# Pool-queue rescheduling of the expert-output scatters: prologue, per-turn order and tail, with a small filler operation

A Trainium2 kernel in raw Bass, reviewed for correctness before it was run.

## The reference

~~~python
import numpy as np
import jax
import jax.numpy as jnp
def _softmax(x, axis=-1):
    return jax.nn.softmax(x, axis=axis)
def _gelu(x):
    return jax.nn.gelu(x, approximate=True)
def _silu(x):
    return jax.nn.silu(x)
def _sigmoid(x):
    return jax.nn.sigmoid(x)
def _layernorm(x, axis=-1, eps=1e-05):
    m = jnp.mean(x, axis=axis, keepdims=True)
    v = jnp.var(x, axis=axis, keepdims=True)
    return (x - m) / jnp.sqrt(v + eps)
def _scatter_add(tgt, idx, src, axis=0):
    return tgt.at[idx].add(src)
def _segment_sum(src, seg, n):
    return jax.ops.segment_sum(src, seg, n)
kernel_name = 'mk_prb_d1_jaxref_r4_d49618'
def setup_inputs(seed: int=0):
    np.random.seed(seed)
    _w = jnp.asarray
    def _L0_attn_setup():
        import jax, jax.numpy as jnp
        import numpy as np
        D_MODEL, D_STATE, D_CONV = (256, 16, 4)
        BATCH, SEQ = (4, 512)
        LN_EPS = 1e-05
        def _causal_depthwise_conv(x_btd, conv_w, conv_b):
            x_bdt = jnp.transpose(x_btd, (0, 2, 1))
            y = jax.lax.conv_general_dilated(x_bdt, conv_w, window_strides=(1,), padding=[(D_CONV - 1, 0)], dimension_numbers=('NCH', 'OIH', 'NCH'), feature_group_count=D_MODEL)
            y = y + conv_b[None, :, None]
            return jnp.transpose(y, (0, 2, 1))
        def _mamba_forward(x, W_in, b_in, conv_w, conv_b, W_bc, b_bc, W_dt, b_dt, A_log, D, W_out, b_out, ln_g, ln_b):
            B_, T, _ = x.shape
            proj = x @ W_in + b_in
            x_ssm, x_gate = jnp.split(proj, 2, axis=-1)
            x_conv = jax.nn.silu(_causal_depthwise_conv(x_ssm, conv_w, conv_b))
            BC = x_conv @ W_bc + b_bc
            Bm, Cm = jnp.split(BC, 2, axis=-1)
            dt = jax.nn.softplus(x_conv @ W_dt + b_dt)
            A = -jnp.exp(A_log)
            def step(h, inp):
                xt, dtt, Bt, Ct = inp
                dA = jnp.exp(dtt[:, :, None] * A)
                h = h * dA + (dtt * xt)[:, :, None] * Bt[:, None, :]
                y = jnp.einsum('bdn,bn->bd', h, Ct) + xt * D
                return (h, y)
            h0 = jnp.zeros((B_, D_MODEL, D_STATE), x.dtype)
            xs = (jnp.swapaxes(x_conv, 0, 1), jnp.swapaxes(dt, 0, 1), jnp.swapaxes(Bm, 0, 1), jnp.swapaxes(Cm, 0, 1))
            _, ys = jax.lax.scan(step, h0, xs)
            y = jnp.swapaxes(ys, 0, 1)
            y = y * jax.nn.silu(x_gate)
            out = y @ W_out + b_out
            res = out + x
            mu = jnp.mean(res, axis=-1, keepdims=True)
            var = jnp.var(res, axis=-1, keepdims=True)
            return (res - mu) * jax.lax.rsqrt(var + LN_EPS) * ln_g + ln_b
        key = jax.random.key(seed)
        ks = jax.random.split(key, 16)
        s_in = 1.0 / np.sqrt(D_MODEL)
        inp = {'x': jax.random.normal(ks[0], (BATCH, SEQ, D_MODEL), dtype=jnp.float32), 'W_in': jax.random.normal(ks[1], (D_MODEL, 2 * D_MODEL), dtype=jnp.float32) * s_in, 'b_in': jnp.zeros((2 * D_MODEL,), jnp.float32), 'conv_w': jax.random.normal(ks[2], (D_MODEL, 1, D_CONV), dtype=jnp.float32) * 0.5, 'conv_b': jnp.zeros((D_MODEL,), jnp.float32), 'W_bc': jax.random.normal(ks[3], (D_MODEL, 2 * D_STATE), dtype=jnp.float32) * s_in, 'b_bc': jnp.zeros((2 * D_STATE,), jnp.float32), 'W_dt': jax.random.normal(ks[4], (D_MODEL, D_MODEL), dtype=jnp.float32) * s_in, 'b_dt': jnp.zeros((D_MODEL,), jnp.float32), 'A_log': jax.random.normal(ks[5], (D_MODEL, D_STATE), dtype=jnp.float32), 'D': jnp.ones((D_MODEL,), jnp.float32), 'W_out': jax.random.normal(ks[6], (D_MODEL, D_MODEL), dtype=jnp.float32) * s_in, 'b_out': jnp.zeros((D_MODEL,), jnp.float32), 'ln_g': jnp.ones((D_MODEL,), jnp.float32), 'ln_b': jnp.zeros((D_MODEL,), jnp.float32)}
        return inp
    _L0_attn_in = _L0_attn_setup()
    def _L0_ffn_setup():
        import jax, jax.numpy as jnp
        import numpy as np
        DIM = 256
        E = 8
        K = 2
        EPS = 1e-05
        def _ln(x, g, b):
            mu = jnp.mean(x, axis=-1, keepdims=True)
            var = jnp.mean(jnp.square(x - mu), axis=-1, keepdims=True)
            return (x - mu) * jax.lax.rsqrt(var + EPS) * g + b
        key = jax.random.key(seed)
        ks = jax.random.split(key, 8)
        H = 2 * DIM
        s_in = 1.0 / np.sqrt(DIM)
        s_h = 1.0 / np.sqrt(H)
        return {'x': jax.random.normal(ks[0], (2, 512, DIM), dtype=jnp.float32), 'gate_w': jax.random.uniform(ks[1], (DIM, E), minval=-s_in, maxval=s_in, dtype=jnp.float32), 'w1': jax.random.uniform(ks[2], (E, DIM, H), minval=-s_in, maxval=s_in, dtype=jnp.float32), 'b1': jax.random.uniform(ks[3], (E, H), minval=-s_in, maxval=s_in, dtype=jnp.float32), 'ln1_g': jnp.ones((E, H), dtype=jnp.float32), 'ln1_b': jnp.zeros((E, H), dtype=jnp.float32), 'w2': jax.random.uniform(ks[4], (E, H, DIM), minval=-s_h, maxval=s_h, dtype=jnp.float32), 'b2': jax.random.uniform(ks[5], (E, DIM), minval=-s_h, maxval=s_h, dtype=jnp.float32), 'ln_g': jnp.ones((DIM,), dtype=jnp.float32), 'ln_b': jnp.zeros((DIM,), dtype=jnp.float32)}
    _L0_ffn_in = _L0_ffn_setup()
    _d = {'L0_attn_x': _L0_attn_in['x'], 'L0_attn_W_in': _L0_attn_in['W_in'], 'L0_attn_b_in': _L0_attn_in['b_in'], 'L0_attn_conv_w': _L0_attn_in['conv_w'], 'L0_attn_conv_b': _L0_attn_in['conv_b'], 'L0_attn_W_bc': _L0_attn_in['W_bc'], 'L0_attn_b_bc': _L0_attn_in['b_bc'], 'L0_attn_W_dt': _L0_attn_in['W_dt'], 'L0_attn_b_dt': _L0_attn_in['b_dt'], 'L0_attn_A_log': _L0_attn_in['A_log'], 'L0_attn_D': _L0_attn_in['D'], 'L0_attn_W_out': _L0_attn_in['W_out'], 'L0_attn_b_out': _L0_attn_in['b_out'], 'L0_attn_ln_g': _L0_attn_in['ln_g'], 'L0_attn_ln_b': _L0_attn_in['ln_b'], 'L0_ffn_gate_w': _L0_ffn_in['gate_w'], 'L0_ffn_w1': _L0_ffn_in['w1'], 'L0_ffn_b1': _L0_ffn_in['b1'], 'L0_ffn_ln1_g': _L0_ffn_in['ln1_g'], 'L0_ffn_ln1_b': _L0_ffn_in['ln1_b'], 'L0_ffn_w2': _L0_ffn_in['w2'], 'L0_ffn_b2': _L0_ffn_in['b2'], 'L0_ffn_ln_g': _L0_ffn_in['ln_g'], 'L0_ffn_ln_b': _L0_ffn_in['ln_b']}
    _x0 = _d['L0_attn_x']
    _d['L0_attn_x'] = jax.random.normal(jax.random.fold_in(jax.random.key(seed), 1), (8, 1024, 256), dtype=_x0.dtype)
    del _x0
    return _d
def reference(L0_attn_x, L0_attn_W_in, L0_attn_b_in, L0_attn_conv_w, L0_attn_conv_b, L0_attn_W_bc, L0_attn_b_bc, L0_attn_W_dt, L0_attn_b_dt, L0_attn_A_log, L0_attn_D, L0_attn_W_out, L0_attn_b_out, L0_attn_ln_g, L0_attn_ln_b, L0_ffn_gate_w, L0_ffn_w1, L0_ffn_b1, L0_ffn_ln1_g, L0_ffn_ln1_b, L0_ffn_w2, L0_ffn_b2, L0_ffn_ln_g, L0_ffn_ln_b):
    def _L0_attn_ref(x, W_in, b_in, conv_w, conv_b, W_bc, b_bc, W_dt, b_dt, A_log, D, W_out, b_out, ln_g, ln_b):
        import jax, jax.numpy as jnp
        import numpy as np
        D_MODEL, D_STATE, D_CONV = (256, 16, 4)
        BATCH, SEQ = (4, 512)
        LN_EPS = 1e-05
        def _causal_depthwise_conv(x_btd, conv_w, conv_b):
            x_bdt = jnp.transpose(x_btd, (0, 2, 1))
            y = jax.lax.conv_general_dilated(x_bdt, conv_w, window_strides=(1,), padding=[(D_CONV - 1, 0)], dimension_numbers=('NCH', 'OIH', 'NCH'), feature_group_count=D_MODEL)
            y = y + conv_b[None, :, None]
            return jnp.transpose(y, (0, 2, 1))
        def _mamba_forward(x, W_in, b_in, conv_w, conv_b, W_bc, b_bc, W_dt, b_dt, A_log, D, W_out, b_out, ln_g, ln_b):
            B_, T, _ = x.shape
            proj = x @ W_in + b_in
            x_ssm, x_gate = jnp.split(proj, 2, axis=-1)
            x_conv = jax.nn.silu(_causal_depthwise_conv(x_ssm, conv_w, conv_b))
            BC = x_conv @ W_bc + b_bc
            Bm, Cm = jnp.split(BC, 2, axis=-1)
            dt = jax.nn.softplus(x_conv @ W_dt + b_dt)
            A = -jnp.exp(A_log)
            def step(h, inp):
                xt, dtt, Bt, Ct = inp
                dA = jnp.exp(dtt[:, :, None] * A)
                h = h * dA + (dtt * xt)[:, :, None] * Bt[:, None, :]
                y = jnp.einsum('bdn,bn->bd', h, Ct) + xt * D
                return (h, y)
            h0 = jnp.zeros((B_, D_MODEL, D_STATE), x.dtype)
            xs = (jnp.swapaxes(x_conv, 0, 1), jnp.swapaxes(dt, 0, 1), jnp.swapaxes(Bm, 0, 1), jnp.swapaxes(Cm, 0, 1))
            _, ys = jax.lax.scan(step, h0, xs)
            y = jnp.swapaxes(ys, 0, 1)
            y = y * jax.nn.silu(x_gate)
            out = y @ W_out + b_out
            res = out + x
            mu = jnp.mean(res, axis=-1, keepdims=True)
            var = jnp.var(res, axis=-1, keepdims=True)
            return (res - mu) * jax.lax.rsqrt(var + LN_EPS) * ln_g + ln_b
        return _mamba_forward(x, W_in, b_in, conv_w, conv_b, W_bc, b_bc, W_dt, b_dt, A_log, D, W_out, b_out, ln_g, ln_b)
    def _L0_ffn_ref(x, gate_w, w1, b1, ln1_g, ln1_b, w2, b2, ln_g, ln_b):
        import jax, jax.numpy as jnp
        import numpy as np
        DIM = 256
        E = 8
        K = 2
        EPS = 1e-05
        def _ln(x, g, b):
            mu = jnp.mean(x, axis=-1, keepdims=True)
            var = jnp.mean(jnp.square(x - mu), axis=-1, keepdims=True)
            return (x - mu) * jax.lax.rsqrt(var + EPS) * g + b
        shape = x.shape
        xf = x.reshape(-1, shape[-1])
        gates = jax.nn.softmax(xf @ gate_w, axis=-1)
        topw, topi = jax.lax.top_k(gates, K)
        topw = topw / jnp.sum(topw, axis=-1, keepdims=True)
        combine = jnp.sum(topw[:, :, None] * jax.nn.one_hot(topi, E, dtype=xf.dtype), axis=1)
        h = jnp.einsum('td,edh->teh', xf, w1) + b1
        h = _ln(h, ln1_g, ln1_b)
        h = jax.nn.gelu(h, approximate=False)
        y = jnp.einsum('teh,ehd->ted', h, w2) + b2
        out = jnp.einsum('ted,te->td', y, combine)
        out = _ln(out + xf, ln_g, ln_b)
        return out.reshape(shape)
    x = L0_attn_x
    xn = _layernorm(x, axis=-1)
    x = x + _L0_attn_ref(xn, L0_attn_W_in, L0_attn_b_in, L0_attn_conv_w, L0_attn_conv_b, L0_attn_W_bc, L0_attn_b_bc, L0_attn_W_dt, L0_attn_b_dt, L0_attn_A_log, L0_attn_D, L0_attn_W_out, L0_attn_b_out, L0_attn_ln_g, L0_attn_ln_b) + _L0_ffn_ref(xn, L0_ffn_gate_w, L0_ffn_w1, L0_ffn_b1, L0_ffn_ln1_g, L0_ffn_ln1_b, L0_ffn_w2, L0_ffn_b2, L0_ffn_ln_g, L0_ffn_ln_b)
    return x
_drawn_inputs = setup_inputs
def setup_inputs(seed=0):
    import zlib
    import numpy as np
    out = dict(_drawn_inputs(seed))
    spreads = {'L0_attn_b_in': (0.0, 0.1),
     'L0_attn_conv_b': (0.0, 0.1),
     'L0_attn_b_bc': (0.0, 0.1),
     'L0_attn_b_dt': (0.0, 0.8),
     'L0_attn_D': (1.0, 0.6),
     'L0_attn_b_out': (0.0, 0.299),
     'L0_attn_ln_g': (1.0, 0.2),
     'L0_attn_ln_b': (0.0, 0.1),
     'L0_ffn_ln1_g': (1.0, 0.6),
     'L0_ffn_ln1_b': (0.0, 0.8),
     'L0_ffn_ln_g': (1.0, 0.2),
     'L0_ffn_ln_b': (0.0, 0.1)}
    factors = {'L0_ffn_b1': 8.0, 'L0_ffn_b2': 8.0}
    for name, (base, spread) in spreads.items():
        noise = np.random.default_rng([zlib.crc32(name.encode()), seed]).standard_normal(out[name].shape)
        drawn = base * np.exp(spread * noise) if base else spread * noise
        out[name] = jnp.asarray(drawn.astype(out[name].dtype))
    for name, factor in factors.items():
        out[name] = (out[name] * factor).astype(out[name].dtype)
    return out
~~~

## The kernel before

This version passed the check below.

Parts that the change does not touch are left out, as marked.

~~~python
import numpy as np
import concourse.bass as bass
from concourse import mybir
from contextlib import ExitStack, contextmanager
ALU = mybir.AluOpType
ACT = mybir.ActivationFunctionType
AX = mybir.AxisListType
F32 = mybir.dt.float32
BF16 = mybir.dt.bfloat16
I32 = mybir.dt.int32
BATCH, SEQ, DIM, STATE, TAPS = 8, 1024, 256, 16, 4
EXPERTS, HIDDEN = 8, 512
P = 128
EPS = 1e-5
KD = DIM // P
KH = HIDDEN // P
TOKENS = BATCH * SEQ
ROW = DIM + 16
TOK = EXPERTS
RING = 8
TILES = TOKENS // P
CHUNK = 512
TPC = CHUNK // P
CHUNKS = TOKENS // CHUNK
PAIRS = STATE // 2
SORTED = 2 * TILES + EXPERTS
LAG = 2
AHEAD = 2
REGION = TILES + 1
FFN_TURNS = SORTED
MAMBA_TURNS = CHUNKS * PAIRS
LOADED = FFN_TURNS + 2
IDLE_BLOCKS = LOADED - 2 * TILES
BLOCKS = EXPERTS * REGION + IDLE_BLOCKS
GROUP = 8
TURNS = TILES // GROUP
PARTS = 3
BC = 2 * STATE
TASKS = [None, "gate0", None, "dt0", "dt1", None, "gate1", None]
BC_TURN = 2
CONV_TURN = 2
GATE_TURN = 6
DT_TAKEN = TASKS.index("dt1") + 1
END_BUFS = 4
CONSTS = 22 + 5
# ... lines 46 to 60 left out
def build_program(nc, x, W_in, b_in, conv_w, conv_b, W_bc, b_bc, W_dt, b_dt, A_log, D_skip, W_out, b_out,
# ... lines 62 to 64 left out
    xnT_d = nc.dram_tensor("xnT_d", [CHUNKS + 2, P, KD * CHUNK], F32).ap()
    ssm_d = nc.dram_tensor("ssm_d", [CHUNKS + 2, P, KD * CHUNK], F32).ap()
    sorted_x = nc.dram_tensor("sorted_x", [BLOCKS * P, ROW], F32).ap()
    expert_d = nc.dram_tensor("expert_d", [TOKENS + P, DIM], F32).ap()
    mamba_d = nc.dram_tensor("mamba_d", [TOKENS + CHUNK, DIM], F32).ap()
    B_rows_d = nc.dram_tensor("B_rows_d", [CHUNKS + 1, STATE, CHUNK], F32).ap()
    b1_parts_d = nc.dram_tensor("b1_parts_d", [PARTS, EXPERTS * HIDDEN], BF16).ap()
    b2_parts_d = nc.dram_tensor("b2_parts_d", [PARTS, EXPERTS * DIM], BF16).ap()
    ctx = ExitStack()
    with ctx:
        def sb(name, shape, dt=F32):
            return ctx.enter_context(nc.sbuf_tensor(name, shape, dt))
        def pb(name, shape):
            return ctx.enter_context(nc.psum_tensor(name, shape, F32))
        def sem(name):
            return ctx.enter_context(nc.semaphore(name))
# ... lines 81 to 104 left out
        eps_col = sb("eps_col", [P, 1])
        half_neg = sb("half_neg", [P, 1])
        mean_var = sb("mean_var", [P, TILES, 2])
        rstd = sb("rstd", [P, TILES])
# ... lines 109 to 136 left out
        FIRST = -(-scan_area.at // ROW)
        FIRST_TURNS = -(-FIRST // GROUP)
        gate_silu.append(scan_area.take(KD, CHUNK))
        dt_sb.append(scan_area.take(KD, CHUNK))
        JOIN = KD * CHUNK + 1
        decay_row, inflow_row, h_row = (scan_area.take(n, JOIN + 1) for n in (2, 2, 4))
        decay, inflow, h_sb = (v.rearrange("p b (k t) -> p b k t", k=KD)[:, :, :, 0:CHUNK] for v in (decay_row, inflow_row, h_row))
        scan_more = Carve(sb("more", [P, 7300]), 7300)
        B_rep = [scan_more.take(2, CHUNK) for _ in range(2)]
        xpad = scan_more.take(KD, TAPS - 1 + CHUNK)
        mid = scan_more.take(KD, CHUNK)
        gated = scan_more.take(KD, CHUNK)
        bc_f = scan_more.take(CHUNK)[0:PARTS * BC, :]
        bc_rest = scan_more.take(CHUNK)[0:PARTS * BC, :]
        bc_parts = [scan_more.take(CHUNK // 2)[0:PARTS * BC, :].bitcast(BF16) for _ in range(2)]
        bc_mid = scan_more.take(CHUNK // 2)[0:PARTS * BC, :].bitcast(BF16)
        mo_stage = sb("mo_stage", [P, KD * CHUNK])
        y_sb = mo_stage[:, :].rearrange("p (q d) -> p q d", d=DIM)
        end_area = Carve(area, TILES * ROW)
        ex, emo, er1, exb, en0, en1, eo = ([end_area.take(2, DIM) for _ in range(END_BUFS)] for _ in range(7))
        more_again = Carve(scan_more.tensor, 7300)
        e_g0, e_g1, e_b0, e_b1 = (more_again.take(DIM) for _ in range(4))
        estats = [more_again.take(2, 2, 6) for _ in range(END_BUFS)]
        emv = [more_again.take(2, 2, 2) for _ in range(END_BUFS)]
        ers, enm = ([more_again.take(2, 2) for _ in range(END_BUFS)] for _ in range(2))
        early = Carve(w1_sb[:, :, :, :].rearrange("p e k h -> p (e k h)"), EXPERTS * KD * HIDDEN)
        stage_T = [early.take(KD, TPC, P) for _ in range(2)]
        ring = Carve(w2_sb[:, :, :, :].rearrange("p e k d -> p (e k d)"), EXPERTS * KH * DIM)
        xn_turn = ring.take(GROUP, DIM)
        ssm_stage = [ring.take(KD, CHUNK) for _ in range(2)]
        logits, probs, masked, top1, top2, scratch = (early.take(GROUP, EXPERTS) for _ in range(6))
        count, upto, not_first = (early.take(EXPERTS, GROUP) for _ in range(3))
        row_next, row_base = early.take(EXPERTS), early.take(EXPERTS)
        in_use = early.take(EXPERTS, TILES)
        expert_f, block_f = early.take(LOADED), early.take(LOADED)
        slot_cmp = early.take(LOADED, EXPERTS)
        slots = early.take(LOADED)
        ones_e = early.take(EXPERTS)
        bsplit = early.take(48)
        bsplit_bf = early.take(PARTS * 48 // 2).bitcast(BF16).rearrange("p (r n) -> p r n", r=PARTS)
        iota_e, iota_tile = early.take(EXPERTS), early.take(TILES)
        t1, t2, t3 = (early.take(GROUP) for _ in range(3))
        place_f = early.take(GROUP, 2)
        h_last = sb("h_last", [P, KD, STATE])
        xin = sb("xin", [P, ROW])
        meta = sb("meta", [P, RING, ROW - DIM])
        meta_tok = meta[:, :, :].bitcast(I32)[:, :, TOK:TOK + 1]
        ffn_xT = sb("ffn_xT", [P, KD, P])
        h_norm = sb("h_norm", [P, HIDDEN])
        h_T = sb("h_T", [P, 2, KH, P])
        y_out = sb("y_out", [P, 2, DIM])
        stats = sb("stats", [P, GROUP, 6])
        turn_mv = sb("turn_mv", [P, GROUP, 2])
        hstats = sb("hstats", [P, 6])
        hmv = sb("hmv", [P, 2])
        hln = sb("hln", [P, 1])
        held = sb("held", [P, 1])
        hrs = sb("hrs", [P, 1])
        tiles_of, tiles_end, skipped = (sb(f"te{i}", [P, EXPERTS]) for i in range(3))
        psY = pb("psY", [P, KD * CHUNK])
        psC = pb("psC", [P, 2 * CHUNK])
        psB = pb("psB", [P, CHUNK])
        psH = pb("psH", [P, HIDDEN])
        psT = pb("psT", [P, HIDDEN])
        psX = pb("psX", [P, HIDDEN])
        psTr = [psH, psT]
        ssm_bank = [psC[:, 0:CHUNK], psC[:, CHUNK:], psB[:, :], psC[:, 0:CHUNK]]
        names = """gate_zero join_zero w_small w_in w_mamba w_ffn w_end biases_in pads_found pad_fill b_split b_split_out b_rows_in consts_pool zeros_ready
            zero_fill x_in ve_ready sqrt_ready xn_ready tr_ready T_copied logits_done xT_store0 xT_store1
            scores_ready exp_ready chosen_ready counts_ready logits_taken placed xn_kept tables_ready pad_ready xn_stored scattered_first scattered dve_chain A_exp diag_ready
            xT_loaded ssm_ready ssm_taken ssm_store0 ssm_store1 gate_ready xpad_free xpad_loaded gate_raw gate_done conv_ready xc_ready bc_ready
            bc_taken bc_rest_ready bc_mid_ready dt_ready bcp_ready soft_taken soft_exp soft_ready dtx_ready seed_done B_stored B_loaded0 B_loaded1 repC_ready
            exp_done dbx_done scan_done hC_done sum_done y_taken yT_ready y_gated out_ready mo_copied mo_stored
            xin_loaded xin_T xT_copied h_ready bn_done var_ready hln_ready rstd_ready norm_done hT_done gelu_done
            y_ready y_copied y_stored pool_consts
            e_bias e_xb e_chain e_var e_ln e_root e_scale e_norm e_gain e_sum""".split()
        names += [f"{n}{q}" for n in ("ex_in", "e_done", "e_store") for q in range(END_BUFS)]
        S = {n: sem(n) for n in names}
        block = ctx.enter_context(nc.Block())
        def column(v, k):
            return v.rearrange("(k p o) -> k p o", p=P, o=1)[k]
        def everywhere(v):
            return v.rearrange("(a n) -> a n", a=1).to_broadcast([P, v.shape[0]])
        small_loads = [
            (gate_sb[:, :, :], gate_w.rearrange("(k p) e -> p k e", p=P)),
            (A_sb[:, :, :], A_log.rearrange("(k p) n -> p k n", p=P)),
            (conv_w_sb[:, :, :], conv_w.rearrange("(k p) o t -> p k (o t)", p=P)),
            (b_out_rep[:, :], everywhere(b_out)),
        ]
        for dst, src, n in ((b_in_sb, b_in, 2 * KD), (conv_b_sb, conv_b, KD), (b_dt_sb, b_dt, KD), (D_sb, D_skip, KD)):
            small_loads += [(dst[:, k:k + 1], column(src, k)) for k in range(n)]
        small_loads += [(b_bc_sb[r * BC:(r + 1) * BC, :], b_bc.rearrange("(p o) -> p o", o=1)) for r in range(PARTS)]
        mamba_loads = [
            (W_dt_sb[:, :, :], W_dt.rearrange("(k p) n -> p k n", p=P)),
            (W_out_sb[:, :, :], W_out.rearrange("(k p) n -> p k n", p=P)),
        ] + [(W_bc_sb[:, :, r, :], W_bc.rearrange("(k p) n -> p k n", p=P)) for r in range(PARTS)]
        w2_loads = [(w2_sb[:, e, :, :], w2[e].rearrange("(k p) d -> p k d", p=P)) for e in range(EXPERTS)]
        w1_loads = [(w1_sb[:, e, :, :], w1[e].rearrange("(k p) h -> p k h", p=P)) for e in range(EXPERTS)]
        rep_loads = [(dst[:, :], src.rearrange("e (k p) -> p (e k)", p=P)) for dst, src in ((g1_T, ln1_g), (be1_T, ln1_b))]
        end_loads = [(dst, everywhere(v)) for dst, v in
                     ((e_g0, ln_g), (e_g1, fln_g), (e_b0, ln_b), (e_b1, fln_b))]
        w1_after, w2_after = -(-early.at // (KD * HIDDEN)), -(-ring.at // (KH * DIM))
        W_SMALL, W_MAMBA = 16 * len(small_loads), 16 * len(mamba_loads)
        W_FFN = 16 * (len(w1_loads) + len(w2_loads) + len(rep_loads))
        @block.sync
        def _(sp):
            for name in ["x_in", "mo_stored"] + [f"e_store{q}" for q in range(END_BUFS)]:
                sp.sem_inc(S[name], 16)
            for dst, src in ((bsplit[:, 0:32], b1), (bsplit[:, 32:48], b2)):
                sp.dma_start(dst, src.rearrange("e h -> (e h)").rearrange("(p c) -> p c", p=P)).then_inc(S["biases_in"], 16)
            def load_x(j):
# ... lines 248 to 332 left out
            with sp.Fori(0, BATCH) as b:
                for half in range(2):
                    for pr in range(PAIRS):
                        c = b * 2 + half
                        u = c * PAIRS + pr
                        if pr == BC_TURN + 2:
                            store_B(c + 1)
                        load_B(u + 2, c + (pr + 2) // PAIRS, (pr + 2) % PAIRS)
                        load_tile(u + 2, (pr + 2) % RING)
                        if pr == 2:
                            store_mamba(c)
# ... lines 344 to 348 left out
            store_mamba(CHUNKS)
            for u in range(MAMBA_TURNS, FFN_TURNS):
                load_tile(u + 2, (u + 2) % RING)
            sp.wait_ge(S["xin_loaded"], 32 * LOADED)
            sp.wait_ge(S["y_stored"], 16 * (FFN_TURNS + LAG + 2))
            sp.wait_ge(S["xT_loaded"], 16 * (CHUNKS + 2))
            sp.wait_ge(S["xpad_loaded"], 16 * (CHUNKS + 2))
# ... lines 356 to 383 left out
        @block.gpsimd
        def _(pool):
            pool.memset(y_out[:, :, :], 0.0).then_inc(S["zeros_ready"], 1)
            pool.memset(xin[:, :], 0.0).then_inc(S["pool_consts"], 1)
            pool.memset(meta[:, :, :], 0.0).then_inc(S["pool_consts"], 1)
            pool.memset(row_all[:, :, DIM + TOK:], 0.0).then_inc(S["pool_consts"], 1)
            pool.wait_ge(S["pool_consts"], 3)
            pool.iota(xin[:, DIM + TOK:DIM + TOK + 1].bitcast(I32), pattern=[[0, 1]], base=TOKENS, channel_multiplier=1
                      ).then_inc(S["pad_ready"], 1)
            pool.iota(meta_tok[:, :, 0], pattern=[[0, RING]], base=TOKENS, channel_multiplier=1).then_inc(S["pool_consts"], 1)
            pool.iota(row_tok, pattern=[[P, TILES]], base=0, channel_multiplier=1).then_inc(S["pool_consts"], 1)
            for k in range(2):
                pool.memset([ident, before][k][:, :], 0.0 if k == 0 else 1.0).then_inc(S["pool_consts"], 1)
            pool.memset(pick[:, :, :], 0.0).then_inc(S["pool_consts"], 1)
            pool.wait_ge(S["pool_consts"], 5 + 3)
            pool.affine_select(out=ident[:, :], in_=ident[:, :], compare_op=ALU.not_equal, fill=1.0, base=0,
                               pattern=[[-1, P]], channel_multiplier=1).then_inc(S["pool_consts"], 1)
            pool.affine_select(out=before[:, :], in_=before[:, :], compare_op=ALU.is_gt, fill=0.0, base=0,
                               pattern=[[1, P]], channel_multiplier=-1).then_inc(S["pool_consts"], 1)
            for r in range(PARTS):
                pool.wait_ge(S["pool_consts"], 5 + 5 + r)
                pool.affine_select(out=pick[:, :, :], in_=pick[:, :, :], compare_op=ALU.not_equal, fill=1.0,
                                   base=-(BC * r + STATE), pattern=[[-1, STATE], [0, P]], channel_multiplier=1
                                   ).then_inc(S["pool_consts"], 1)
            pool.memset(ones[:, :], 1.0).then_inc(S["pool_consts"], 1)
            pool.memset(ones_bf[:, :], 1.0).then_inc(S["pool_consts"], 1)
            pool.memset(eps_col[:, :], EPS).then_inc(S["pool_consts"], 1)
            pool.memset(half_neg[:, :], -0.5).then_inc(S["pool_consts"], 1)
            pool.memset(h_T[:, :, :, :], 0.0).then_inc(S["pool_consts"], 1)
            pool.memset(ones_e, 1.0).then_inc(S["pool_consts"], 1)
            pool.memset(not_first, 1.0).then_inc(S["pool_consts"], 1)
            pool.memset(expert_of[:, 0:AHEAD], 0).then_inc(S["pool_consts"], 1)
            for v, step in ((iota_e[:, :], 1), (iota_tile[:, :], P), (slots, 1), (row_next, REGION * P), (row_base, REGION * P)):
                pool.iota(v, pattern=[[step, v.shape[1]]], base=0, channel_multiplier=0,
                          allow_small_or_imprecise_dtypes=True).then_inc(S["pool_consts"], 1)
            pool.wait_ge(S["pool_consts"], CONSTS - 1)
            pool.memset(not_first[:, :, 0:1], 0.0).then_inc(S["pool_consts"], 1)
            for i in range(TILES):
                if i % GROUP == 0:
                    pool.wait_ge(S["xn_kept"], i // GROUP + 1 + 1)
                    pool.wait_ge(S["placed"], i // GROUP + 1)
                for k in range(2):
                    pool.indirect_dma_start(
                        out=sorted_x, out_offset=bass.IndirectOffsetOnAxis(ap=place[:, i, k:k + 1], axis=0),
                        in_=row_all[:, i, :], in_offset=None).then_inc(S["scattered_first" if i < FIRST else "scattered"], 16)
            pool.sem_inc(S["dbx_done"], 2)
            def scatter_y(slot, buf):
                pool.indirect_dma_start(out=expert_d, out_offset=bass.IndirectOffsetOnAxis(ap=meta_tok[:, slot, :], axis=0),
                                        in_=y_out[:, buf, :], in_offset=None, compute_op=ALU.add).then_inc(S["y_stored"], 16)
            def y_at_hand(u):
                pool.wait_ge(S["y_copied"], u + 1 + 1)
                pool.wait_ge(S["y_stored"], 16 * (u + 2))
            pool.wait_ge(S["zero_fill"], 16 * 6)
            scatter_y((-2 - LAG) % RING, 0)
            pool.wait_ge(S["scattered"], 16 * 2 * (TILES - FIRST))
            pool.wait_ge(S["xn_stored"], 16 * TURNS)
            pool.memset(gate_silu[1], 0.0).then_inc(S["gate_zero"], 1)
            pool.memset(h_sb[:, 2:4], 0.0).then_inc(S["gate_zero"], 1)
            for v in (decay_row, inflow_row):
                pool.memset(v[:, :, CHUNK:CHUNK + 1], 0.0).then_inc(S["join_zero"], 1)
            def inflow_of(s, n, k, g, chunk):
                par = n // 2 % 2
                pool.wait_ge(S[f"B_loaded{par}"], 16 * (chunk * (PAIRS // 2) + n // 4 + 1))
                pool.wait_ge(S["scan_done"], s + 2 - k)
                if n == 0:
                    pool.wait_ge(S["dtx_ready"], g + 1)
                pool.tensor_tensor(inflow[:, k], dtx, B_rep[par][:, k].rearrange("p (a t) -> p a t", a=1).to_broadcast([P, KD, CHUNK]),
                                   ALU.mult).then_inc(S["dbx_done"], 1)
            for k in range(2):
                inflow_of(k, k, k, 0, 0)
            with pool.Fori(0, BATCH) as b:
                for half in range(2):
                    for pr in range(PAIRS):
                        c = b * 2 + half
                        s = c * STATE + pr * 2
                        chunk = c + (pr + 1) // PAIRS
                        y_at_hand(c * PAIRS + pr - 1)
                        inflow_of(s + 2, (pr * 2 + 2) % STATE, 0, c + 1, chunk)
                        inflow_of(s + 3, (pr * 2 + 3) % STATE, 1, c + 1, chunk)
                        scatter_y((pr - 1 - LAG) % RING, (pr - 1) % 2)
            for u in range(MAMBA_TURNS - 1, FFN_TURNS + LAG):
                y_at_hand(u)
                scatter_y((u - LAG) % RING, u % 2)
            pool.wait_ge(S["y_stored"], 16 * (FFN_TURNS + LAG + 2))
            pool.wait_ge(S["mo_stored"], 16 * (CHUNKS + 1) + 16)
            pool.wait_ge(S["xT_loaded"], 16 * (CHUNKS + 2))
            pool.wait_ge(S["exp_done"], CHUNKS * STATE + 2)
            pool.wait_ge(S["dbx_done"], CHUNKS * STATE + 2 + 2)
            pool.wait_ge(S["w_end"], 16 * len(end_loads))
            pool.tensor_tensor(e_b0, e_b0, e_b1, ALU.add).then_inc(S["e_bias"], 1)
            pool.wait_ge(S["e_bias"], 1)
            for u in range(TILES // 2):
                q, k = u % END_BUFS, u // END_BUFS
                pool.wait_ge(S[f"ex_in{q}"], 48 * (k + 1))
                if k > 0:
                    pool.wait_ge(S["e_sum"], u - END_BUFS + 1)
                pool.tensor_tensor(exb[q], ex[q], e_b0.rearrange("p (o d) -> p o d", o=1).to_broadcast([P, 2, DIM]), ALU.add
                                   ).then_inc(S["e_xb"], 1)
        @block.scalar
        def _(act):
            for name in ("xT_store0", "xT_store1", "ssm_store0", "ssm_store1"):
                act.sem_inc(S[name], 16)
            for dst, src in small_loads:
                act.dma_start(dst, src).then_inc(S["w_small"], 16)
            act.wait_ge(S["pool_consts"], CONSTS)
            def root_of(j):
                act.wait_ge(S["ve_ready"], j + 1)
                nc.scalar.activation(rstd[:, bass.ds(j * GROUP, GROUP)], mean_var[:, bass.ds(j * GROUP, GROUP), 1],
                                     ACT.Sqrt, bias=eps_col[:, 0:1]).then_inc(S["sqrt_ready"], 1)
            def exp_of(j):
                act.wait_ge(S["scores_ready"], j + 1)
                nc.scalar.activation(probs, scratch, ACT.Exp).then_inc(S["exp_ready"], 1)
            def copy_T(j):
                for q in range(GROUP):
                    half, t = q // TPC, q % TPC
                    if t == 0:
                        act.wait_ge(S[f"xT_store{half}"], j * 16 + 16)
                    act.wait_ge(S["tr_ready"], j * GROUP + q + 1 + 1)
                    nc.scalar.activation(stage_T[half][:, :, t, :], psTr[q % 2][:, 0:KD * P].rearrange("p (k t) -> p k t", k=KD),
                                         ACT.Copy).then_inc(S["T_copied"], 1)
                    if t == TPC - 1:
                        act.wait_ge(S["T_copied"], j * GROUP + q + 1)
                        act.dma_start(xnT_d[bass.ds(j * 2 + half, 1)].rearrange("o p n -> p (o n)"),
                                      stage_T[half].rearrange("p k t n -> p (k t n)")).then_inc(S[f"xT_store{half}"], 16)
            def keep(j):
                act.wait_ge(S["xn_ready"], (j + 1) * GROUP)
                nc.scalar.activation(xn_all[:, bass.ds(j * GROUP, GROUP), :], xn_turn[:, :, :], ACT.Copy
                                     ).then_inc(S["xn_kept"], 1)
                act.wait_ge(S["xn_kept"], j + 2)
                if not isinstance(j, int):
                    act.wait_ge(S["xn_stored"], 16 * j)
                act.dma_start(expert_d[bass.ds(j * (GROUP * P), GROUP * P), :].rearrange("(n p) d -> p n d", p=P),
                              xn_all[:, bass.ds(j * GROUP, GROUP), :]).then_inc(S["xn_stored"], 16)
# ... lines 517 to 563 left out
            def copy_y(u, slot, buf, e):
                act.wait_ge(S["y_ready"], u + 1)
                act.wait_ge(S["y_stored"], u * 16 + 16)
                nc.scalar.activation(y_out[:, buf, :], psX[:, DIM:2 * DIM], ACT.Copy, scale=meta[:, slot, bass.ds(e, 1)]
                                     ).then_inc(S["y_copied"], 1)
# ... lines 569 to 610 left out
            def copy_sum(c):
                act.wait_ge(S["sum_done"], c * PAIRS + 2)
                act.wait_ge(S["mo_stored"], c * 16 + 16)
                nc.scalar.activation(y_sb[:, :, :], psY[:, :].rearrange("p (q d) -> p q d", q=TPC), ACT.Copy
# ... lines 615 to 641 left out
            with act.Fori(0, BATCH) as b:
                for half in range(2):
                    for pr in range(PAIRS):
                        c = b * 2 + half
                        u = c * PAIRS + pr
                        s = c * STATE + pr * 2
                        g, ahead = c + 1, 1 - half
                        state = [(pr * 2 + 2 + k) % STATE for k in range(2)]
                        par = half if pr < PAIRS - 1 else ahead
                        e, e_y = expert(u), expert(u - LAG)
                        if pr == 0:
                            copy_sum(c)
# ... lines 654 to 664 left out
                        with_gelu()
                        copy_y(u, (pr - LAG) % RING, pr % 2, e_y)
                        gelu(u, pr % 2, e)
                        if pr == BC_TURN + 1:
# ... lines 669 to 675 left out
            copy_sum(CHUNKS)
            for u in range(MAMBA_TURNS, FFN_TURNS):
                e, e_y = expert(u), expert(u - LAG)
                copy_xT(u + 1)
                hidden_root(u)
                with_gelu()
                copy_y(u, (u - LAG) % RING, u % 2, e_y)
                gelu(u, u % 2, e)
                with_exp()
            for u in range(FFN_TURNS, FFN_TURNS + LAG):
                copy_y(u, (u - LAG) % RING, u % 2, expert(u - LAG))
            def root(k, off):
                q = off % END_BUFS
# ... lines 689 to 706 left out
            PAIRS_E = TILES // 2
# ... lines 708 to 722 left out
        def _(pe):
# ... lines 724 to 736 left out
            RANKS_AFTER = GROUP - 3
# ... lines 738 to 891 left out
            with pe.Fori(0, BATCH) as b:
                for half in range(2):
                    for pr in range(PAIRS):
                        c = b * 2 + half
                        u = c * PAIRS + pr
                        s = c * STATE + pr * 2
                        g, ahead = c + 1, 1 - half
                        state = [(pr * 2 + 2 + k) % STATE for k in range(2)]
                        par = half if pr < PAIRS - 1 else ahead
                        e_down, e_up = expert(u - 1), expert(u + 1)
                        transpose_h(u)
                        up(u + 1, e_up)
                        if pr == 0:
                            for k in range(2):
                                spread_C(s + 2 + k, state[k], k, par, g)
                            project_out(c)
                        if pr == PAIRS - 1:
                            add_up(u, pr % 2)
                        if TASKS[pr] == "gate0":
# ... lines 911 to 924 left out
                        transpose_x(u + 2)
                        if pr == PAIRS - 1:
                            transpose_sum(c + 1)
                        down(u - 1, (pr + 1) % 2, e_down)
                        if pr != PAIRS - 1:
                            add_up(u, pr % 2)
                        if pr == BC_TURN:
                            wait_taken("gate0", g)
                            task("bc", g)
            project_out(CHUNKS)
            with pe.Fori(0, (FFN_TURNS - MAMBA_TURNS) // 2) as j:
                for k in range(2):
                    u = MAMBA_TURNS + j * 2 + k
                    e_down, e_up = expert(u - 1), expert(u + 1)
                    transpose_h(u)
                    up(u + 1, e_up)
                    transpose_x(u + 2)
                    down(u - 1, 1 - k, e_down)
            down(FFN_TURNS - 1, 1, expert(FFN_TURNS - 1))
            pe.wait_ge(S["mo_copied"], CHUNKS + 1)
            with pe.Fori(0, TILES // 2 // END_BUFS) as k:
# ... lines 946 to 955 left out
        def _(dve):
            V = nc.vector
# ... lines 958 to 984 left out
            def normalise(j):
# ... lines 986 to 988 left out
                for q in range(GROUP):
                    t = bass.ds(j * GROUP + q, 1)
                    v = xn_all[:, t, :].rearrange("p o d -> p (o d)")
                    if q == 0:
                        dve.wait_ge(S["tr_ready"], j * GROUP + 1)
                        dve.wait_ge(S["xn_kept"], j + 1)
                    V.tensor_scalar(xn_turn[:, q, :], v, mean_var[:, t, 0], rstd[:, t], ALU.subtract, ALU.mult
                                    ).then_inc(S["xn_ready"], 1)
            big = [P, GROUP, EXPERTS]
# ... lines 998 to 1006 left out
            def choose(given, top, best):
                step(V.tensor_reduce(best[:, :], given, AX.X, ALU.max))
                step(V.tensor_tensor(scratch, given, per_tile(best), ALU.is_ge))
                step(V.tensor_scalar(scratch, scratch, -float(EXPERTS), None, ALU.mult))
                step(V.tensor_tensor(scratch, scratch, per_expert(iota_e), ALU.add))
                step(V.tensor_reduce(t3[:, :], scratch, AX.X, ALU.min))
                step(V.tensor_tensor(top, scratch, per_tile(t3), ALU.is_equal))
            def choices(j):
# ... lines 1015 to 1017 left out
                step(V.reciprocal(t1[:, :], t1[:, :]))
                step(V.tensor_tensor(probs, probs, per_tile(t1), ALU.mult))
                choose(probs, top1, t1)
                step(V.tensor_scalar(scratch, top1, -2.0, None, ALU.mult))
                step(V.tensor_tensor(masked, probs, scratch, ALU.add))
                choose(masked, top2, t2)
                V.tensor_tensor(scratch, top1, top2, ALU.add).then_inc(S["chosen_ready"], 1)
                step(V.tensor_tensor(t3[:, :], t1[:, :], t2[:, :], ALU.add))
                step(V.reciprocal(t3[:, :], t3[:, :]))
                step(V.tensor_tensor(masked, probs, scratch, ALU.mult))
                step(V.tensor_tensor(row_all[:, tiles, DIM:DIM + EXPERTS], masked, per_tile(t3), ALU.mult))
            def places(j):
                tiles = bass.ds(j * GROUP, GROUP)
# ... lines 1031 to 1033 left out
                step(V.tensor_tensor_scan(upto.rearrange("p e t -> p (e t)"), not_first.rearrange("p e t -> p (e t)"),
                                          count.rearrange("p e t -> p (e t)"), 0.0, ALU.mult, ALU.add))
                step(V.tensor_tensor(count, upto, count, ALU.subtract))
                step(V.tensor_tensor(count, count, of_expert(row_next), ALU.add))
# ... lines 1038 to 1041 left out
                for k, top in enumerate((top1, top2)):
                    step(V.tensor_tensor(scratch, probs, top, ALU.mult))
                    step(V.tensor_reduce(place_f[:, :, k], scratch, AX.X, ALU.add))
                hold()
# ... lines 1046 to 1048 left out
            STEPS_B = 1 + 3 + 2 * 6 + 2 + 4 + 6 + 4
# ... lines 1050 to 1058 left out
            def scan_of(u, n, k, half):
# ... lines 1060 to 1065 left out
                if half == 0:
                    a = V.tensor_tensor_scan(h_row[:, buf, 0:JOIN], decay_row[:, k, 0:JOIN], inflow_row[:, k, 0:JOIN], 0.0,
                                             ALU.mult, ALU.add)
                else:
                    for hd in range(KD):
                        a = V.tensor_tensor_scan(h_sb[:, buf, hd], decay[:, k, hd], inflow[:, k, hd], h_last[:, hd, n:n + 1],
                                                 ALU.mult, ALU.add)
                a.then_inc(S["scan_done"], 1)
            def keep_last(u, n):
# ... lines 1075 to 1077 left out
            def times_C(u, n, k, half):
# ... lines 1079 to 1084 left out
                V.tensor_tensor(h, h, psC[:, k * CHUNK:(k + 1) * CHUNK].rearrange("p (a t) -> p a t", a=1)
                                .to_broadcast([P, KD, CHUNK]), ALU.mult).then_inc(S["hC_done"], 1)
            def hidden_stats(u):
                dve.wait_ge(S["h_ready"], u + 1)
# ... lines 1089 to 1092 left out
            def hidden_norm(u):
                dve.wait_ge(S["rstd_ready"], u + 1)
                dve.wait_ge(S["hT_done"], u + 1)
                V.tensor_scalar(h_norm[:, :], psH[:, :], hmv[:, 0:1], hrs[:, 0:1], ALU.subtract, ALU.mult
                                ).then_inc(S["norm_done"], 1)
            def pad_left(zero):
# ... lines 1099 to 1108 left out
            def convolve(g, hd):
                dve.wait_ge(S["xpad_loaded"], 16 * (g + 1))
                for t in range(TAPS):
                    src, w = xpad[:, hd, t:t + CHUNK], conv_w_sb[:, hd, t:t + 1]
                    if t == 0:
                        a = V.tensor_scalar(mid[:, hd], src, w, conv_b_sb[:, hd:hd + 1], ALU.mult, ALU.add)
                    else:
                        chain.wait()
                        a = V.scalar_tensor_tensor(mid[:, hd], src, w, mid[:, hd], ALU.mult, ALU.add)
                    if t == TAPS - 1 and hd == KD - 1:
                        a.then_inc(S["conv_ready"], 1)
# ... lines 1120 to 1129 left out
            def finish_dt(g, par):
# ... lines 1131 to 1133 left out
                dve.wait_ge(S["dbx_done"], g * STATE + 2)
                V.tensor_tensor(dtx, dt_sb[par], x_conv, ALU.mult).then_inc(S["dtx_ready"], 1)
            def gate(c, par):
                dve.wait_ge(S["yT_ready"], c + 1)
                dve.wait_ge(S["gate_done"], c + 1)
                V.tensor_tensor(gated, psY[:, :].rearrange("p (a t) -> p a t", a=KD), gate_silu[par], ALU.mult
                                ).then_inc(S["y_gated"], 1)
            dve.wait_ge(S["w_small"], W_SMALL)
            for hd in range(KD):
                V.tensor_scalar(diagD[:, hd, :], ident[:, :], D_sb[:, hd:hd + 1], None, ALU.mult).then_inc(S["diag_ready"], 1)
            for hd in range(KD):
                convolve(0, hd)
# ... lines 1146 to 1153 left out
            step(V.tensor_reduce(tiles_of[:, :], in_use, AX.X, ALU.add))
            step(V.tensor_tensor_scan(tiles_end[:, :], ones_e, tiles_of[:, :], 0.0, ALU.mult, ALU.add))
            step(V.tensor_scalar(skipped[:, :], tiles_of[:, :], -1.0, float(REGION), ALU.mult, ALU.add))
            shape = [1, LOADED, EXPERTS]
            along = lambda v: v[0:1, :].rearrange("p (o e) -> p o e", o=1).to_broadcast(shape)
# ... lines 1159 to 1162 left out
            step(V.tensor_copy(expert_of[:, AHEAD:], expert_f[0:1, :]))
            step(V.tensor_tensor(slot_cmp[0:1], slot_cmp[0:1], along(skipped), ALU.mult))
            step(V.tensor_reduce(block_f[0:1, :], slot_cmp[0:1], AX.X, ALU.add))
            step(V.tensor_tensor(block_f[0:1, :], block_f[0:1, :], slots[0:1, :], ALU.add))
            step(V.tensor_scalar(block_f[0:1, :], block_f[0:1, :], float(P), None, ALU.mult))
            V.tensor_copy(row_of[:, :], block_f[0:1, :]).then_inc(S["tables_ready"], 1)
            bc_residue(0, 0)
# ... lines 1170 to 1175 left out
            PER_CHUNK = KD * TAPS - 1 + 1
            with dve.Fori(0, BATCH) as b:
                with chain.turn(b, BATCH, 2 * PER_CHUNK + PAIRS):
                    for half in range(2):
                        for pr in range(PAIRS):
                            c = b * 2 + half
                            u = c * PAIRS + pr
                            g, ahead = c + 1, 1 - half
                            scan_of(u, pr * 2, 0, half)
# ... lines 1185 to 1206 left out
            copy_mo(CHUNKS)
            with dve.Fori(MAMBA_TURNS, FFN_TURNS) as u:
                hidden_stats(u)
                hidden_norm(u)
# ... lines 1211 to 1213 left out
            def sums(k, off):
# ... lines 1215 to 1217 left out
                for t in range(2):
                    e_chain.mark(V.scalar_tensor_tensor(emo[q][:, t, :], ex[q][:, t, :], rstd[:, bass.ds(tile + t, 1)],
                                                        emo[q][:, t, :], ALU.mult, ALU.add))
                for t in range(2):
                    e_chain.mark(V.bn_stats(estats[q][:, t, 1, :], er1[q][:, t, :]))
# ... lines 1223 to 1231 left out
            def scales(k, off):
                q = off % END_BUFS
                dve.wait_ge(S["e_root"], k * END_BUFS + off + 1)
                V.scalar_tensor_tensor(enm[q], emv[q][:, :, :, 0], -1.0, ers[q], ALU.mult, ALU.mult).then_inc(S["e_scale"], 1)
            def gains(k, off):
                q = off % END_BUFS
                dve.wait_ge(S["e_norm"], k * END_BUFS + off + 1)
                for v, gain in ((en0, e_g0), (en1, e_g1)):
                    a = V.tensor_tensor(v[q], v[q], two(gain), ALU.mult)
                a.then_inc(S["e_gain"], 1)
            PAIRS_E = TILES // 2
            PER_PAIR = 2 + 4
# ... lines 1244 to 1258 left out
_INS = ['L0_attn_x', 'L0_attn_W_in', 'L0_attn_b_in', 'L0_attn_conv_w', 'L0_attn_conv_b', 'L0_attn_W_bc', 'L0_attn_b_bc',
# ... lines 1260 to 1262 left out
def kernel(**inputs):
# ... lines 1264 to 1269 left out
    for name in _INS:
        a = _np.ascontiguousarray(inputs[name])
        arrays[name] = a
        args.append(nc.dram_tensor(name, a.shape, _mybir.dt.from_np(a.dtype), kind="ExternalInput").ap())
    args.append(nc.dram_tensor("out", (BATCH, SEQ, DIM), F32, kind="ExternalOutput").ap())
# ... lines 1275 to 1278 left out
~~~

## The change

The change issues each turn's accumulate-scatter of expert outputs in the same turn in which the Scalar engine copies them, instead of one turn later, after the next two inflow products. The two start-up scatters of zeros now both stand ahead of the loop, so that inside the loop a turn runs its two inflows, waits for its own `y_out` half and scatters it. A one-column Pool multiply into a new `pool_held` tensor sits between those waits and the scatter. The tail starts one turn later to match.

~~~diff
--- before.py
+++ after.py
@@ -191,8 +191,9 @@
         hmv = sb("hmv", [P, 2])
         hln = sb("hln", [P, 1])
         held = sb("held", [P, 1])
         hrs = sb("hrs", [P, 1])
+        pool_held = sb("pool_held", [P, 1])
         tiles_of, tiles_end, skipped = (sb(f"te{i}", [P, EXPERTS]) for i in range(3))
         psY = pb("psY", [P, KD * CHUNK])
         psC = pb("psC", [P, 2 * CHUNK])
         psB = pb("psB", [P, CHUNK])
@@ -432,10 +433,14 @@
                                         in_=y_out[:, buf, :], in_offset=None, compute_op=ALU.add).then_inc(S["y_stored"], 16)
             def y_at_hand(u):
                 pool.wait_ge(S["y_copied"], u + 1 + 1)
                 pool.wait_ge(S["y_stored"], 16 * (u + 2))
+                pool.tensor_tensor(pool_held[:, :], half_neg[:, :], half_neg[:, :], ALU.mult)
             pool.wait_ge(S["zero_fill"], 16 * 6)
-            scatter_y((-2 - LAG) % RING, 0)
+            for k in range(2):
+                if k > 0:
+                    pool.wait_ge(S["y_stored"], 16 * k)
+                scatter_y((k - 2 - LAG) % RING, k)
             pool.wait_ge(S["scattered"], 16 * 2 * (TILES - FIRST))
             pool.wait_ge(S["xn_stored"], 16 * TURNS)
             pool.memset(gate_silu[1], 0.0).then_inc(S["gate_zero"], 1)
             pool.memset(h_sb[:, 2:4], 0.0).then_inc(S["gate_zero"], 1)
@@ -456,13 +461,13 @@
                     for pr in range(PAIRS):
                         c = b * 2 + half
                         s = c * STATE + pr * 2
                         chunk = c + (pr + 1) // PAIRS
-                        y_at_hand(c * PAIRS + pr - 1)
                         inflow_of(s + 2, (pr * 2 + 2) % STATE, 0, c + 1, chunk)
                         inflow_of(s + 3, (pr * 2 + 3) % STATE, 1, c + 1, chunk)
-                        scatter_y((pr - 1 - LAG) % RING, (pr - 1) % 2)
-            for u in range(MAMBA_TURNS - 1, FFN_TURNS + LAG):
+                        y_at_hand(c * PAIRS + pr)
+                        scatter_y((pr - LAG) % RING, pr % 2)
+            for u in range(MAMBA_TURNS, FFN_TURNS + LAG):
                 y_at_hand(u)
                 scatter_y((u - LAG) % RING, u % 2)
             pool.wait_ge(S["y_stored"], 16 * (FFN_TURNS + LAG + 2))
             pool.wait_ge(S["mo_stored"], 16 * (CHUNKS + 1) + 16)
~~~

## The check

The check is the build for the chip, then a run in the instruction-level simulator with its race detector on. The run must end, and the outputs must be finite and agree with the reference within bounds. The ways it can end:

A. it passes
B. a data race: two accesses to the same memory (SBUF, PSUM or DRAM) that nothing orders, a PSUM bank conflict among them
C. a semaphore race: a wait that different increments can meet, or an increment or clear that is not ordered with a wait and can change what the wait sees
D. deadlock or hang: instructions wait on each other for ever, whether the build finds the cycle, the simulator stops, or the run times out
E. NaN or inf turns up in an output or on the way
F. wrong values: finite, but they differ from the reference by more than the check allows
G. a read of memory that was never written or still holds another tile's data, or an access out of bounds
H. the build refuses the kernel: no space, an operand or instruction that the hardware rules do not allow, or a check of the builder such as low-precision accumulation
I. the chip stops the program with an error

## The review, before the run

**Sequence on Pool.** Old order: hand(-1), inflow_0, scatter(-1), hand(0), inflow_1, scatter(0), and so on. New order: inflow_0, hand(0), scatter(0), inflow_1, hand(1), scatter(1). In both, hand(u) lies between inflow_u and inflow_{u+1}. Only scatter(u) moves, to before inflow_{u+1}. No wait is placed ahead of a loop inflow that was not there before, so no new cycle with the `scan_done`, `dbx_done` or `y_copied` producers appears.

**Scatter count.** MAMBA_TURNS = 16·8 = 128, FFN_TURNS = 136, LAG = 2.
- Old: 1 + 128 + 11 (u = 127..137) = 140.
- New: 2 + 128 + 10 (u = 128..137) = 140.
- The final wait `16 * (FFN_TURNS + LAG + 2)` is 16·140, which still matches.

**Slots and halves.** The prologue uses `(k - 2 - LAG) % RING`: slots 4 and 5 with buffers 0 and 1. The old pair was the same. PAIRS = RING = 8, so `(pr - LAG) % RING` equals (u-2)%8 and `pr % 2` equals u%2. This agrees with `copy_y(u, (pr - LAG) % RING, pr % 2, e_y)`.

**y_stored.** Prologue k=1 waits for 16, and hand(u) waits for 16·(u+2), which covers scatters -2..u-1. One scatter is in flight at a time, so no partial DMA count can satisfy a wait early. Accumulates to the same token row stay serial. `copy_y(u)` waits for 16·(u+1), meaning scatter u-2 has left that half.

**y_copied.** The `u + 1 + 1` target needs one starting increment, whose source is not shown, and this is unchanged. The dropped wait for 1 was met by that start value. Scatter(-1) needs only the zeros: `pool.memset(y_out...)` signals `zeros_ready`. The `zero_fill` wait, which already covered scatter(-2), also stands ahead of scatter(-1), although its producer is not shown. `copy_y(1)` cannot overwrite half 1 before `y_stored` reaches 32.

**Scatter(-1) before the `xn_stored` wait.** `meta_tok` is TOKENS + p in every slot at this point. It therefore adds zeros to pad rows only, while the `keep` stores write rows below TOKENS. Scatter(-2) already stood there. The wait for 16 separates the two accumulates on the pad rows.

**meta reuse.** `load_tile` first writes slot 5 for tile 5, at turn 3. Scatters now finish no later than before, so the hidden reuse guard only becomes easier to meet.

**Lost transitive order.** Completion of scatter(u-1) used to imply that Pool had passed turn u's `scan_done` wait. It no longer does. The visible `inflow_of` waits explicitly on `B_loaded`, `scan_done` and `dtx_ready`. A hidden user could have leaned on it, but that is unlikely.

**The filler.** `pool.tensor_tensor(pool_held[:, :], half_neg[:, :], half_neg[:, :], ALU.mult)` reads a column that Pool set to -0.5 before its `CONSTS - 1` wait. The result is 0.25 and is never read. Shapes and dtype match, and no PSUM is involved. It costs one tiny SBUF allocation.

**Least trust: `pool_held`.** It is written 138 times with no semaphore between consecutive writes. Earlier Pool code does wait between overlapping writes, for example before `pool.memset(not_first[:, :, 0:1], 0.0)`.
- The Trainium skill's GPSIMD Engine Reference warns about a Pool instruction reading partitions that a different core wrote.
- Here each core rewrites only its own partitions with the same value, and nothing reads it. That is same-engine, in-order write after write, with no read-after-write.
- A detector strict about write-after-write within one engine would flag it at the second turn. The older `held` column suggests a similar filler already exists, but its use is not shown.

**Numerics.** The same addends reach `expert_d` in the same order.

Chances: A 0.75, B 0.13, C 0.03, D 0.03, E 0.01, F 0.02, G 0.01, H 0.02, I 0.00.

Forecast: A.

## The result

The version failed with a data race.

~~~text
RaceCondition: Single-core race (core 0)
WRITE(pool_held) without proper synchronization with prior op WRITE(pool_held) which is Pool instruction #173, but this WRITE is only synchronized with Pool instructions through #172.
Prior Instruction I-1748 :  PL TensorTensor wait:S[y_stored]>=R[Pool_tmp_1745] out=[dt.float32@pool_held_set:[[1, 128], [1, 1]]] in=[dt.float32@half_neg_set:[[1, 128], [1, 1]], dt.float32@half_neg_set:[[1, 128], [1, 1]]] op=AluOpType.mult 
Current Instruction I-1770 :  PL TensorTensor wait:S[y_stored]>=R[Pool_tmp_1767] out=[dt.float32@pool_held_set:[[1, 128], [1, 1]]] in=[dt.float32@half_neg_set:[[1, 128], [1, 1]], dt.float32@half_neg_set:[[1, 128], [1, 1]]] op=AluOpType.mult 
~~~

## The repair

A later version passed the same check. Against the failing version:

~~~diff
--- before.py
+++ after.py
@@ -203,19 +203,19 @@
         psTr = [psH, psT]
         ssm_bank = [psC[:, 0:CHUNK], psC[:, CHUNK:], psB[:, :], psC[:, 0:CHUNK]]
         names = """gate_zero join_zero w_small w_in w_mamba w_ffn w_end biases_in pads_found pad_fill b_split b_split_out b_rows_in consts_pool zeros_ready
             zero_fill x_in ve_ready sqrt_ready xn_ready tr_ready T_copied logits_done xT_store0 xT_store1
             scores_ready exp_ready chosen_ready counts_ready logits_taken placed xn_kept tables_ready pad_ready xn_stored scattered_first scattered dve_chain A_exp diag_ready
             xT_loaded ssm_ready ssm_taken ssm_store0 ssm_store1 gate_ready xpad_free xpad_loaded gate_raw gate_done conv_ready xc_ready bc_ready
             bc_taken bc_rest_ready bc_mid_ready dt_ready bcp_ready soft_taken soft_exp soft_ready dtx_ready seed_done B_stored B_loaded0 B_loaded1 repC_ready
             exp_done dbx_done scan_done hC_done sum_done y_taken yT_ready y_gated out_ready mo_copied mo_stored
             xin_loaded xin_T xT_copied h_ready bn_done var_ready hln_ready rstd_ready norm_done hT_done gelu_done
-            y_ready y_copied y_stored pool_consts
+            y_ready y_copied y_held y_stored pool_consts
             e_bias e_xb e_chain e_var e_ln e_root e_scale e_norm e_gain e_sum""".split()
         names += [f"{n}{q}" for n in ("ex_in", "e_done", "e_store") for q in range(END_BUFS)]
         S = {n: sem(n) for n in names}
         block = ctx.enter_context(nc.Block())
         def column(v, k):
             return v.rearrange("(k p o) -> k p o", p=P, o=1)[k]
         def everywhere(v):
             return v.rearrange("(a n) -> a n", a=1).to_broadcast([P, v.shape[0]])
         small_loads = [
@@ -428,19 +428,22 @@
                         out=sorted_x, out_offset=bass.IndirectOffsetOnAxis(ap=place[:, i, k:k + 1], axis=0),
                         in_=row_all[:, i, :], in_offset=None).then_inc(S["scattered_first" if i < FIRST else "scattered"], 16)
             pool.sem_inc(S["dbx_done"], 2)
             def scatter_y(slot, buf):
                 pool.indirect_dma_start(out=expert_d, out_offset=bass.IndirectOffsetOnAxis(ap=meta_tok[:, slot, :], axis=0),
                                         in_=y_out[:, buf, :], in_offset=None, compute_op=ALU.add).then_inc(S["y_stored"], 16)
             def y_at_hand(u):
                 pool.wait_ge(S["y_copied"], u + 1 + 1)
                 pool.wait_ge(S["y_stored"], 16 * (u + 2))
-                pool.tensor_tensor(pool_held[:, :], half_neg[:, :], half_neg[:, :], ALU.mult)
+                if not isinstance(u, int):
+                    pool.wait_ge(S["y_held"], u + 2)
+                    pool.tensor_tensor(pool_held[:, :], half_neg[:, :], half_neg[:, :], ALU.mult).then_inc(S["y_held"], 1)
+            pool.sem_inc(S["y_held"], 2)
             pool.wait_ge(S["zero_fill"], 16 * 6)
             for k in range(2):
                 if k > 0:
                     pool.wait_ge(S["y_stored"], 16 * k)
                 scatter_y((k - 2 - LAG) % RING, k)
             pool.wait_ge(S["scattered"], 16 * 2 * (TILES - FIRST))
             pool.wait_ge(S["xn_stored"], 16 * TURNS)
             pool.memset(gate_silu[1], 0.0).then_inc(S["gate_zero"], 1)
             pool.memset(h_sb[:, 2:4], 0.0).then_inc(S["gate_zero"], 1)
~~~

## Which parts matter

Each of these was run through the same check:

- only the part of the repair at lines 212 to 212 (from `y_ready y_copied y_stored pool_consts`) of the failing version: failed with a data race, as before

## Why

**The fault.** The change adds one line to `y_at_hand`: `pool.tensor_tensor(pool_held[:, :], half_neg[:, :], half_neg[:, :], ALU.mult)`. It has no `.then_inc(...)`, so it never announces its own completion. Every call writes the same 128 × 1 column. The failing version makes 128 calls in the loop and 10 in the tail (u = 128 to 137), 138 writes in all.

The report names a `WRITE(pool_held)` against a prior `WRITE(pool_held)`. Both are Pool `TensorTensor` instructions with `half_neg` as both inputs, which identifies this line at both ends. Both wait on `y_stored` against a register, which fits two turns of the `Fori` body rather than the tail, where the values are constants.

**Why the existing waits do not order the two writes.**
- `y_copied` for turn u+1 comes from the Scalar engine, and no wait of that engine before it shows multiply u finished.
- `y_stored` at `16 * (u + 2)` covers the scatter issued after the previous multiply. That scatter reads `y_out` and `meta_tok`. Being issued later on the same queue does not make it wait for the multiply to finish.
- `scan_done` comes closest of these three. In turn u the two inflows wait for s+4 (s+2+2 with k = 0, s+3+2-1 with k = 1). In turn u+1, where s is larger by 2, they wait for s+6. If `scan_done` starts at 2, that means scans 0 to s+3 are done. Scans s+2 and s+3 consume the two inflows Pool wrote in turn u, and the second of those stands directly before multiply u.

So at multiply u+1, Pool's own work is known finished up to the instruction just before multiply u. This matches "Pool instruction #173 ... only synchronized with Pool instructions through #172". The starting value of `scan_done` and the scan's own waits are in lines left out, so the match is a consistent reading rather than a proof.

**What the repair does.** Three things work together:
- `.then_inc(S["y_held"], 1)` announces each multiply.
- `pool.wait_ge(S["y_held"], u + 2)` precedes it.
- `pool.sem_inc(S["y_held"], 2)` supplies the start.

Before turn u the count is 2 plus u finished multiplies, exactly u + 2. Each multiply therefore waits for every earlier one, and turn 0 is met by the start value.

`if not isinstance(u, int)` removes the ten tail multiplies, leaving 128. By the count the chain would also have held there (2 + 128 = 130 at u = 128), so the guard is not needed for order if the wait and increment run in the tail too. That form was not run.

The name `y_held` only declares the semaphore. The run with that line alone failed with the same race, so the cure lies in the second hunk. Its pieces were not run separately.

The repair is a real ordering, not a suppression. What it orders has no visible consumer: no line shown reads `pool_held`, and every write stores 0.25. Deleting the multiply would also remove the race (not run).

**What is unrelated.** The earlier scatter, the two-step prologue and the later tail start all remain in the passing version, so they are not at fault.

**Not settled.** Which trip the two instructions belong to is not shown. Nor is whether the version passes without the multiply, or why the start value is 2 rather than 0.

## On a chip

Harm on a chip is unlikely: in the code shown nothing reads `pool_held`, and every write stores the same value. The Trainium skill's GPSIMD Engine Reference says a Pool instruction's completion does not hold back the next one and that each core serves its own 16 partitions. The hazard it describes is a read of another core's partitions, which this line does not make, so on this evidence the objection is the checker's; no chip run is shown.

## The review in hindsight

The review named the exact place and mechanism under "Least trust: `pool_held`" and wrote "A detector strict about write-after-write within one engine would flag it at the second turn." It still forecast A, with 0.13 on B.

The step that went wrong is "That is same-engine, in-order write after write, with no read-after-write." It took issue order plus harmless data to be enough, though the check's data-race ending turns on whether anything orders the two accesses.

The printed code argued the other way. Near the top of the Pool block, `pool.memset(xin[:, :], 0.0)` is followed by `pool.wait_ge(S["pool_consts"], 3)` and only then by the `iota` into a column of `xin`. The `iota` takes no tensor input, so this is a pure write after write on one engine, and it is guarded by a semaphore. The repeated `inflow` writes likewise carry `dbx_done` and wait on `scan_done`. The new multiply was the one repeated Pool write in the loop with no increment, so no wait could refer to it directly.

The review cited one such guard, on `not_first`, and then set it aside. It also mentioned the `held` column, whose use is left out, as the review itself noted, and which could therefore support nothing.

Its counts, slots and semaphore arithmetic for the moved scatter were sound, and the passing version bears them out.

## What to carry to other kernels

When a change adds an instruction that writes a fixed scratch buffer on every trip, look for a wait or an explicit drain that shows it finished before the next write; the plainest is a wait on its own semaphore increment. Being on the same engine, in program order, with an unread result did not satisfy the race detector here. A wait on a DMA issued after such an instruction does not prove the instruction finished. If the result is not needed, the write deserves the same scrutiny as one that is.
